# A change to a kernel

A Trainium2 kernel in raw Bass. Each change is traced through the code before it is run; then its result is given, and at the end why.

## The inputs

From the reference program:

~~~python
kernel_name = 'mk_conv_seq_d2_conv_nchw512_r4_d43c47'
~~~

The reference program's inputs, by name, type and shape:

~~~text
x: float32 [2, 128, 56, 56]
L0_conv_w_qs: float32 [128, 128]
L0_conv_b_qs: float32 [128]
L0_conv_w_vs: float32 [128, 128]
L0_conv_b_vs: float32 [128]
L0_conv_mix_w: float32 [2, 16]
L0_conv_w_out: float32 [128, 128]
L0_conv_bn_gamma: float32 [128]
L0_conv_bn_beta: float32 [128]
L1_conv_gamma: float32 [1, 128, 1, 1]
L1_conv_w_qkv: float32 [384, 128]
L1_conv_w_out: float32 [128, 128]
L1_conv_cpb_w0: float32 [32, 2]
L1_conv_cpb_b0: float32 [32]
L1_conv_cpb_w1: float32 [32, 32]
L1_conv_cpb_b1: float32 [32]
L1_conv_cpb_w2: float32 [8, 32]
L1_conv_cpb_b2: float32 [8]
~~~

## The kernel

This version passes the check below. Parts that the changes do not touch are left out, as marked.

~~~python
import numpy as np
import concourse.bass as bass
from concourse import mybir
from contextlib import ExitStack
F32, F16, BF16 = mybir.dt.float32, mybir.dt.float16, mybir.dt.bfloat16
ALU, ACT, AX = mybir.AluOpType, mybir.ActivationFunctionType, mybir.AxisListType
NB, C, H, W = 2, 128, 56, 56
N = H * W
HP = H // 2
NP = HP * HP
QB = 8 * W
ROWS8 = H // 8
QT = 2 * W
TILES = QB // QT
QT0 = 128
HD = 16
D = 2 * H - 1
DR = D + 1
TROWS = 4
TC = TROWS * D
ROUNDS = DR // (4 * TROWS)
BROWS = H + 7
MROWS = H + 6
SPLIT = 31
HALF = NP // 2
INV_BN = float(np.float32(1.0) / np.sqrt(np.float32(1.0 + 1e-5)))
LN_EPS = 1e-5
MAXROW = 48
QW, KW, VW, OW, BV, BQ, BK, WG = 0, 256, 512, 576, 704, 768, 770, 772
C_ID, C_SEL, C_FLIP, C_ONE, C_QM, C_KM, C_MEAN, C_EPS, CW = 0, 128, 132, 188, 189, 191, 193, 321, 322
S_W0Y, S_W0X, S_W1, S_W2, S_B0, S_B1, S_B2, S_WQ, S_BQ, S_GBN, S_BETA, S_GLN, SW = (
    0, 128, 256, 384, 512, 513, 514, 515, 643, 644, 645, 646, 647)
B_SUM, B_MEAN, B_LOG, B_TOP, B_EXP, B_DEN, B_GBN, BW = 0, 2, 4, 20, 28, 44, 52, 53
A_Q, A_K, A_QM, A_KM, AW = 0, 2, 4, 6, 8
NET = [(step - depth, depth) for step in range(ROUNDS + 2) for depth in (2, 1, 0) if 0 <= step - depth < ROUNDS]
NET_HIDDEN = [layer for layer in NET if layer[1] < 2]
RING, RING0, PV = 3, 4, 7
PRE, POST = 14, 16
GROUPS0, GROUPS1 = 4, 2
FIRST1 = NB * GROUPS0 * ROWS8
class Unit:
# ... lines 42 to 57 left out
    def queries(self, t):
        return QT0 // 2 if self.u == ROWS8 - 1 and t == 3 else QT0
UNITS = [Unit(i) for i in range(FIRST1 + NB * GROUPS1 * ROWS8)]
BASE = [0]
for unit in UNITS:
    BASE.append(BASE[-1] + unit.tiles)
STEPS = [(unit, kt) for unit in UNITS for kt in range(unit.tiles)]
LAST = len(STEPS)
class Plan:
    def __init__(self):
        self.pairs = {(s, w): [] for s in range(-PRE, LAST + POST) for w in "ab"}
        self.jobs = {(s, w): [] for s in range(-PRE, LAST + POST) for w in "ab"}
        self.deal_pairs()
        self.place_jobs()
        self.number()
    def start(self, i):
        return BASE[i] if i >= 0 else -7
    def window(self, unit):
        first, end = self.start(unit.i - 1) - 1, BASE[unit.i] - 1
        if not unit.biased and 0 < unit.u < ROWS8 - 1:
            return (first, end - 1) if unit.u % 2 else (first - 1, end)
        return first - (not unit.biased and unit.u > 0), end
    def deal_pairs(self):
        for unit in UNITS:
            places = [(s, w) for s in range(*self.window(unit)) for w in "ab"]
            for k, what in enumerate(unit.work):
                self.pairs[places[k * len(places) // len(unit.work)]].append((unit, k, *what))
    def place_jobs(self):
# ... lines 86 to 89 left out
        for unit in UNITS:
# ... lines 91 to 94 left out
            if unit.biased:
                put(BASE[i] - 10 if i > FIRST1 else BASE[i] - 1, "a", "s", i, 0)
                put(BASE[i] - 1, "a", "s", i, 1)
            else:
                put(BASE[i] - 1, "a", "s", i, 0)
            put(BASE[i + 1] + (8 if i >= FIRST1 else 7), "b", "o", i)
        for n in range(len(NET)):
            put(n, "b", "n", n)
        put(2, "a", "x", 0)
        put(4, "a", "x", 1)
        for group in range(1, len(UNITS) // ROWS8):
            first = UNITS[group * ROWS8]
            if not first.biased:
                at = BASE[first.i - 3]
                put(at, "b", "k", group, 0, 0)
                put(at + 2, "b", "k", group, 1, 0)
                put(at + 4, "b", "v", group, 0)
                continue
            before = range(BASE[first.i - 4], BASE[first.i - 2] + UNITS[first.i - 2].tiles - 3)
            todo = [("k", group, n, p) for n in range(7) for p in range(2)] + [("v", group, m) for m in range(4)]
            for k, job in enumerate(todo):
                put(before[k * len(before) // len(todo)], "b", *job)
        for b in range(NB):
            first = FIRST1 + b * GROUPS1 * ROWS8
            steps = range(BASE[first - 6], BASE[first - 4])
            for n in range(7):
                at = steps[2 * n * len(steps) // 14]
                put(at, "b", "m", b, n)
                put(at + 1, "b", "w", b, n)
    def number(self):
        self.ring, self.nth = {}, {}
        self.order, count = [], {}
        for s in range(-PRE, LAST + POST):
            for w in "ab":
                for unit, k, p, t, c in self.pairs[s, w]:
                    for r in range(2):
                        self.add(("c", unit.i, k, r), count)
                for job in self.jobs[s, w]:
                    self.add(job, count)
    def add(self, job, count):
        self.ring[job] = len(self.order)
        kind = "stack" if job[0] in "qk" else job[0]
        self.nth[job] = count.get(kind, 0)
        count[kind] = self.nth[job] + 1
        self.order.append(job)
    def last(self, kind, match):
        return max(self.nth[j] + 1 for j in self.order if j[0] in kind and match(j))
PLAN = Plan()
def bank_of(job):
    return RING0 + PLAN.ring[job] % RING
def build(nc, x, small, mixes, consts, wg0, wg1, out):
    ctx = ExitStack()
    with ctx:
        def sb(name, shape, dt=F32):
            return ctx.enter_context(nc.sbuf_tensor(name, shape, dt))
        def sem(name):
            return ctx.enter_context(nc.semaphore(name))
        src = [sb(f"src{b}", [C, N]) for b in range(NB)]
        xacc = sb("xacc", [C, NB * N])
        cst = sb("cst", [128, CW])
        sml = sb("sml", [128, SW])
        bar = sb("bar", [128, BW])
# ... lines 157 to 176 left out
        rden = sb("rden", [QT, 4, TILES])
# ... lines 178 to 183 left out
        P = ctx.enter_context(nc.psum_tensor("P", [128, 8, 512], F32))
# ... lines 185 to 196 left out
        t_hi = nc.dram_tensor("t_hi", (8, DR * D), F16)
        t_lo = nc.dram_tensor("t_lo", (8, DR * D), F16)
        t_bf = nc.dram_tensor("t_bf", (8, DR * D), BF16)
        g_bias = nc.dram_tensor("g_bias", (8, QT, D * W), F16)
        g_max = nc.dram_tensor("g_max", (8, QT, (D - 1) * W), BF16)
        d_den = nc.dram_tensor("d_den", (4, QB), F32)
        d_rden = nc.dram_tensor("d_rden", (4, QB), F32)
# ... lines 204 to 228 left out
        q_flat = q_stack[:, :, :].rearrange("k a n -> k (a n)")
        mean = cst[:, C_MEAN:C_MEAN + 128]
        IDLE0 = PLAN.last("k", lambda j: j[1] < NB * GROUPS0)
        def key_columns(group, p, n, rows):
            return keys[group % 2][rows, p, n * 512:(n + 1) * 512].rearrange("k (a c) -> k a c", c=64)[:, :, 0:W]
        def stack_source(job):
            if job[0] == "q":
                unit = UNITS[job[1]]
                return src[unit.b][:, unit.u * QB:(unit.u + 1) * QB], job[2], QB
            first = UNITS[job[1] * ROWS8]
            if first.biased:
                return src[first.b][:, job[2] * QB:(job[2] + 1) * QB], job[3], QB
            return pooled[first.b][:, job[2] * HALF:(job[2] + 1) * HALF], 0, HALF
        def group_of(job):
            return UNITS[job[1]].group if job[0] in "qso" else job[1]
        def is_biased(group):
            return group >= NB * GROUPS0
        def loads(group):
            nth = group // 2 + 1
            return 16 * (5 * min(nth, NB * GROUPS0 // 2) + max(0, nth - NB * GROUPS0 // 2))
        def load_group(eng, group):
            k = group % 2
            if is_biased(group):
                eng.dma_start(wg[k][:, :], wg1[(group - NB * GROUPS0) % GROUPS1]).then_inc(wg_loaded[k], 16)
                return
            packed = wg0[group % GROUPS0]
            eng.dma_start(wg[k][:, :], packed).then_inc(wg_loaded[k], 16)
            for s in range(4):
                p, r = s // 2, s % 2
                eng.dma_start(quarter[k][32 * s:32 * s + 24, :], packed[64 * r:64 * r + 24, BQ + p:BK + p + 1])\
                    .then_inc(wg_loaded[k], 16)
        block = ctx.enter_context(nc.Block())
        @block.sync
        def _(sp):
            sp.dma_start(cst[:, :], consts).then_inc(small_loaded, 16)
            sp.dma_start(src[0][:, :], x[0]).then_inc(x_loaded[0], 16)
            sp.dma_start(sml[:, :], small).then_inc(small_loaded, 16)
# ... lines 266 to 291 left out
            def stage_max(i, p):
                unit = UNITS[i]
                rows = g_max[4 * unit.g + 2 * p:4 * unit.g + 2 * p + 2, :, unit.u * QB:unit.u * QB + MROWS * W]
                sp.dma_start(mstage[0:QT, p, :, :], rows.rearrange("s p n -> p s n")).then_inc(mbias_in[p], 16)
            def stage_rows(i, lo, hi, arrived):
                unit = UNITS[i]
                rows = g_bias[4 * unit.g:4 * unit.g + 4, :, unit.u * QB + lo * W:unit.u * QB + hi * W]
                sp.dma_start(bstage[0:QT, :, lo * W:hi * W], rows.rearrange("s p n -> p s n")).then_inc(arrived, 16)
# ... lines 300 to 305 left out
            for i in range(FIRST1 - 1, len(UNITS)):
                k = i - FIRST1
                if i >= FIRST1 and k:
                    sp.wait_ge(lower_free, k)
                    stage_rows(i, 0, SPLIT, lower_in)
                if i + 2 < len(UNITS):
                    sp.wait_ge(neg_made[0], FIRST1 + k + 2)
                    stage_max(i + 2, 0)
                if i >= FIRST1 and i + 1 < len(UNITS):
                    sp.wait_ge(upper_free, k + 1)
                    stage_rows(i + 1, SPLIT, BROWS, upper_in)
                if i + 2 < len(UNITS):
                    sp.wait_ge(neg_made[1], k + 2)
                    stage_max(i + 2, 1)
                if i > FIRST1 and UNITS[i - 1].g == GROUPS1 - 1:
                    unit = UNITS[i - 1]
                    sp.wait_ge(added, i)
# ... lines 323 to 330 left out
        def _(pool):
            G = nc.gpsimd
# ... lines 333 to 339 left out
            G.iota(pos[:, 0, :], pattern=[[1, DR]], base=-(H - 1), channel_multiplier=0,
                   allow_small_or_imprecise_dtypes=True).then_inc(pos_made, 1)
            G.memset(vals0[0], 1.0)
            G.memset(vals0[1], 1.0).then_inc(cleared, 1)
            def scale_weights(group):
                k = group % 2
                pool.wait_ge(wg_loaded[k], loads(group))
                if is_biased(group):
                    qb, kb, n = wg[k][:, BQ:BQ + 2], wg[k][:, BK:BK + 2], 2
                    qm, km, one = (cst[:, c:c + 1] for c in (C_QM + 1, C_KM + 1, C_ONE))
                    G.tensor_scalar(wg[k][:, KW:KW + 256], wg[k][:, KW:KW + 256], HD ** -0.5, None, ALU.mult)
                else:
# ... lines 352 to 360 left out
            def weigh_output(group):
                first = UNITS[group * ROWS8]
                k, at = group % 2, 2 * first.g + first.b
                pool.wait_ge(pi_made, 1)
                G.tensor_scalar(wg[k][:, OW:OW + 128], wg[k][:, OW:OW + 128], pi[:, at:at + 1], None, ALU.mult)\
                    .then_inc(wout_ready, 1)
# ... lines 367 to 414 left out
            for unit in UNITS:
# ... lines 416 to 420 left out
                if i == FIRST1 + 1:
# ... lines 422 to 426 left out
                    pool.wait_ge(cleared, 5)
                if unit.u == 1 and 1 <= unit.group < len(UNITS) // ROWS8 - 1:
                    pool.wait_ge(yproj, unit.group * ROWS8)
                    load_group(pool, unit.group + 1)
# ... lines 431 to 435 left out
        def _(pe):
            mm = nc.tensor.matmul
            def free(job):
                n = PLAN.ring[job] - RING
# ... lines 440 to 459 left out
                elif last[1] == 0:
                    pe.wait_ge(pi_act, 1)
                else:
                    pe.wait_ge(pi_dve, 1)
            def first_pass(unit, k, p, t, c):
                if k == 0:
                    group = unit.group
                    pe.wait_ge(stacked, 1 + max(PLAN.nth["q", unit.i, int(unit.biased)],
                                                PLAN.last("k", lambda j: j[1] == group) - 1))
                elif not unit.biased and (p, t, c) == (1, 3, 0) and unit.u < ROWS8 - 1:
                    pe.wait_ge(stacked, 1 + PLAN.nth["q", unit.i + 1, 0])
                for r in range(2):
                    job = ("c", unit.i, k, r)
                    free(job)
                    if unit.biased:
                        o = P[0:QT, bank_of(job), 0:QB]
                        rows = slice(64 * r, 64 * r + 48)
                        mm(o.rearrange("q (a n) -> q a n", n=W), q_stack[rows, 2 * (unit.i % 2) + p, t * QT:(t + 1) * QT],
                           key_columns(unit.group, p, c, rows), start=True, stop=True).then_inc(scores_made, 1)
                    else:
                        h = 2 * p + r
                        rows = slice(32 * h, 32 * h + 24)
                        at, size = unit.slot * QB + unit.tile0 + t * QT0, unit.queries(t)
                        mm(P[0:size, bank_of(job), 0:HALF], q_flat[rows, at:at + size],
                           keys0[unit.group % 2][rows, c * HALF:(c + 1) * HALF], start=True, stop=True)\
                            .then_inc(scores_made, 1)
            def scores(s, p):
                unit, kt = STEPS[s]
                n = 2 * s + p
                if n >= 2:
                    pe.wait_ge(exp_done, n - 1)
                if kt == 0:
                    pe.wait_ge(shifted, 1 + PLAN.nth["s", unit.i, p if unit.biased else 0])
                for r in range(2):
                    if unit.biased:
                        rows = slice(64 * r, 64 * r + 49)
                        mm(P[:, 2 * p + r, 0:QB], keys[unit.group % 2][rows, p, kt * 128:(kt + 1) * 128],
                           q_two[unit.i % 2][rows, p, :], start=True, stop=False, skip_group_check=True)
                    else:
                        rows = slice(32 * (2 * p + r), 32 * (2 * p + r) + 25)
                        last = mm(P[0:QT, 2 * p + r, 0:QB], keys0[unit.group % 2][rows, kt * QT:(kt + 1) * QT],
                                  q_two[unit.i % 2][rows, 0, :], start=True, stop=True, skip_group_check=True)
                if not unit.biased:
                    last.then_inc(st_made, 1)
            def biases(s, p):
                unit, kt = STEPS[s]
                nth = unit.i - FIRST1 + 1
                if kt == 0 and p == 0:
                    pe.wait_ge(upper_in, 16 * nth)
                if H - 2 - 2 * kt in (SPLIT - 1, SPLIT - 2) and p == 0:
                    pe.wait_ge(lower_in, 16 * nth)
                for r in range(2):
                    for e in range(2):
                        at = (H - 1 - 2 * kt - e) * W
                        last = mm(P[64 * e:64 * e + W, 2 * p + r, 0:QB], flip[:, :],
                                  bstage[0:QT, 2 * p + r, at:at + QB], start=False, stop=True, skip_group_check=True)
                last.then_inc(st_made, 1)
            def values(s):
                unit, kt = STEPS[s]
                pe.wait_ge(exp_done, 2 * s + 2)
                if kt == 0:
                    pe.wait_ge(vals_made, PLAN.last("v", lambda j: j[1] == unit.group))
                    if unit.i:
                        pe.wait_ge(sums_made, unit.i)
                kr = unit.keys
                table = vals[unit.group % 2] if unit.biased else vals0[unit.group % 2]
                for h in range(4):
                    last = mm(P[32 * h:32 * h + HD + 1, PV, 0:QB], table[0:kr, kt, h, :], probs[0:kr, s % 3, h, :],
                              start=kt == 0, stop=kt == unit.tiles - 1, skip_group_check=True)
                    if h == 0 and unit.biased and kt == 16:
                        last.then_inc(upper_free, 1)
                    if h == 0 and unit.biased and kt == unit.tiles - 1:
                        last.then_inc(lower_free, 1)
                last.then_inc(pv_done, 1)
            def project(job):
                tokens, p, width = stack_source(job)
                group = group_of(job)
                first = UNITS[group * ROWS8]
                c = "qk".index(job[0])
                if first.biased:
                    at = (QW, KW)[c] + 128 * p
                    weights = wg[group % 2][:, at:at + 128]
                else:
                    weights = narrow[group % 2][:, c, :, :].rearrange("c s j -> c (s j)")
                pe.wait_ge(wg_ready, group + 1)
                if first.biased:
                    pe.wait_ge(ln_done, ROWS8 * (first.b + 1))
                elif job[0] == "k":
                    pe.wait_ge(pooled_made, first.b + 1)
                else:
                    pe.wait_ge(x_loaded[first.b], 16)
                free(job)
                mm(P[:, bank_of(job), 0:width], weights, tokens, start=True, stop=True)\
                    .then_inc(proj_made, 1)
            def project_values(job):
                _, group, m = job
                first = UNITS[group * ROWS8]
                if first.biased:
                    pe.wait_ge(ln_done, ROWS8 * (first.b + 1))
                else:
                    pe.wait_ge(pooled_made, first.b + 1)
                free(job)
                tokens = src[first.b] if first.biased else pooled[first.b]
                for slot in range(7):
                    for e in range(2 if first.biased else 1):
                        rows = W if first.biased else QT
                        at = (7 * m + slot) * QT + e * W
                        last = mm(P[64 * e:64 * e + rows, bank_of(job), 64 * slot:64 * slot + 64], tokens[:, at:at + rows],
                                  wg[group % 2][:, VW:VW + 64], start=True, stop=True)
                last.then_inc(vproj, 1)
            def turn_maxima(job):
                _, i, p = job
                unit = UNITS[i]
                pe.wait_ge(neg_made[p], 1 + (i - FIRST1 if p else i))
                free(job)
                bank = bank_of(job)
                slot = 2 * (i % 2) + p if unit.biased else unit.slot
                mm(P[:, bank, 0:QB], eye16[:, :], q_stack[:, slot, :], start=True, stop=False, skip_group_check=True)
                if unit.biased:
                    for t in range(TILES):
                        last = mm(P[:, bank, t * QT:(t + 1) * QT], negmax1[:, p, t, :], ident, start=False, stop=True,
                                  skip_group_check=True)
                else:
                    if unit.tile0:
                        mm(P[:, bank, 0:QT0 // 2], negmax0[:, (i - 1) % 2, 3, :], eye16[:, QT0 // 2:QT0], start=False,
                           stop=True, skip_group_check=True)
                    for t in range(unit.wide):
                        size, at = unit.queries(t), unit.tile0 + t * QT0
                        width = min(size, QB - at)
                        last = mm(P[:, bank, at:at + width], negmax0[0:size, i % 2, t, :], eye16[0:size, 0:width],
                                  start=False, stop=True, skip_group_check=True)
                last.then_inc(neg_turned, 1)
            def project_out(job):
                _, j = job
                unit = UNITS[j]
                if not unit.biased:
                    pe.wait_ge(wout_ready, unit.group + 1)
                pe.wait_ge(scaled_made, j + 1)
                free(job)
                mm(P[:, bank_of(job), 0:QB], wg[unit.group % 2][:, OW:OW + 128], scaled[:, :], start=True, stop=True)\
                    .then_inc(yproj, 1)
            def network(job):
                n = job[1]
                r, depth = NET[n]
                o = P[:, bank_of(job), 0:TC]
                if depth:
                    pe.wait_ge(net_dve, NET_HIDDEN.index((r, depth - 1)) + 1)
                    free(job)
                    w = (S_W1, S_W2)[depth - 1]
                    mm(o, sml[:, w:w + 128], lots[:, 2 + depth, 0:TC], start=True, stop=True).then_inc(net_mm, 1)
                else:
                    pe.wait_ge(pos_steps, 4)
                    free(job)
                    o = o.rearrange("h (a c) -> h a c", c=D)
                    rows = posq[:, 4 * r:4 * r + 4].unsqueeze(2).broadcast_to([128, TROWS, D])
                    mm(o, sml[:, S_W0Y:S_W0Y + 128], rows, start=True, stop=False)
                    mm(o, sml[0:1, S_W0X:S_W0X + 128], pos[0:1, 4, 0:D].unsqueeze(1).broadcast_to([1, TROWS, D]),
                       start=False, stop=True).then_inc(net_mm, 1)
            def mixture(job):
                bank = bank_of(job)
                if job[1] == 0:
                    pe.wait_ge(sums_of_x, 2)
                    free(job)
                    mm(P[:, bank, 0:2], sml[:, S_WQ:S_WQ + 128], bar[:, B_SUM:B_SUM + 2], start=True, stop=True)\
                        .then_inc(pi_mm, 1)
                else:
                    pe.wait_ge(mix_loaded, 16)
                    pe.wait_ge(pi_act, 1)
                    free(job)
                    for k in range(8):
                        last = mm(P[:, bank, 2 * k:2 * k + 2], mix[:, 128 * k:128 * k + 128], bar[:, B_MEAN:B_MEAN + 2],
                                  start=True, stop=True)
                    last.then_inc(pi_mm, 1)
            def moment(job):
                kind, b, n = job
                if kind == "m":
                    pe.wait_ge(added, GROUPS0 * ROWS8 * (b + 1))
                    free(job)
                    mm(P[:, bank_of(job), 0:QB], mean, xacc[:, b * N + n * QB:b * N + (n + 1) * QB], start=True, stop=True)\
                        .then_inc(ln_mean, 1)
                else:
                    pe.wait_ge(ln_sq, ROWS8 * b + n + 1)
                    free(job)
                    mm(P[:, bank_of(job), 0:QB], mean, lnt[:, 0, :], start=True, stop=True).then_inc(ln_var, 1)
            def beside(s, w):
                for job in PLAN.jobs[s, w]:
                    if job[0] in "qk":
                        project(job)
                    elif job[0] == "v":
                        project_values(job)
                    elif job[0] == "s":
                        turn_maxima(job)
                    elif job[0] == "o":
                        project_out(job)
                    elif job[0] == "n":
                        network(job)
                    elif job[0] == "x":
                        mixture(job)
                    else:
                        moment(job)
            pe.wait_ge(small_loaded, 32)
            pe.wait_ge(cleared, 1)
            for s in range(-PRE, LAST + POST):
                inside = 0 <= s < LAST
                biased = inside and STEPS[s][0].biased
                for p, w in enumerate("ab"):
                    if biased:
                        for pair in PLAN.pairs[s, w]:
                            first_pass(*pair)
                    if inside:
                        scores(s, p)
                    if biased:
                        biases(s, p)
                    else:
                        for pair in PLAN.pairs[s, w]:
                            first_pass(*pair)
                    beside(s, w)
                if 1 <= s <= LAST:
                    values(s - 1)
        @block.scalar
        def _(act):
            A = nc.scalar.activation
            act.wait_ge(small_loaded, 32)
            def residual(b):
                act.wait_ge(x_loaded[b], 16)
                A(xacc[:, b * N:(b + 1) * N], src[b][:, :], ACT.Identity, bias=sml[:, S_BETA:S_BETA + 1]).then_inc(xacc_made, 1)
            act.wait_ge(pos_steps, 1)
            A(pos[:, 2, :], pos[:, 1, :], ACT.Ln, bias=1.0).then_inc(logs_made, 1)
            def exponentials(s, p):
                unit, kt = STEPS[s]
                kr = unit.keys
                act.wait_ge(st_made, 2 * s + p + 1)
                if p == 0 and s >= 3:
                    act.wait_ge(pv_done, s - 2)
                A(probs[0:kr, s % 3, 2 * p:2 * p + 2, :], P[0:kr, 2 * p:2 * p + 2, 0:QB], ACT.Exp).then_inc(exp_done, 1)
            def high_part(job):
                _, p, width = stack_source(job)
                group, n = group_of(job), PLAN.nth[job]
                k, c = group % 2, "qk".index(job[0])
                act.wait_ge(proj_made, n + 1)
                if n >= 2:
                    act.wait_ge(stacked, n - 1)
                bias = biases[k][:, (A_QM, A_KM)[c] + p:(A_QM, A_KM)[c] + p + 1]
                if is_biased(group):
                    mask = cst[:, (C_QM, C_KM)[c] + 1:(C_QM, C_KM)[c] + 2]
                else:
                    mask = marks[:, 2 * c:2 * c + 1]
                A(high[:, n % 2, 0:width], P[:, bank_of(job), 0:width], ACT.Identity, bias=bias, scale=mask)\
                    .then_inc(high_made, 1)
            def shift(job):
                _, i, p = job
                act.wait_ge(neg_turned, PLAN.nth[job] + 1)
                A(q_two[i % 2][:, p, :], P[:, bank_of(job), 0:QB], ACT.Copy).then_inc(shifted, 1)
            def network(job):
                n = job[1]
                r, depth = NET[n]
                act.wait_ge(net_mm, n + 1)
                if r and depth < 2:
                    act.wait_ge(net_dve, NET_HIDDEN.index((r - 1, depth)) + 1)
                elif r:
                    act.wait_ge(table_made, 3 * r)
                b = (S_B0, S_B1, S_B2)[depth]
                A(lots[:, depth, 0:TC], P[:, bank_of(job), 0:TC], ACT.Identity, bias=sml[:, b:b + 1]).then_inc(net_act, 1)
            def mixture(job):
                if job[1] == 0:
                    act.wait_ge(pi_mm, 1)
                    A(bar[:, B_MEAN:B_MEAN + 2], P[:, bank_of(job), 0:2], ACT.Identity, bias=sml[:, S_BQ:S_BQ + 1],
                      scale=1.0 / N).then_inc(pi_act, 1)
                else:
                    act.wait_ge(pi_dve, 4)
                    A(bar[:, B_EXP:B_EXP + 16], bar[:, B_LOG:B_LOG + 16], ACT.Exp).then_inc(pi_act, 1)
            def moment(job):
                kind, b, n = job
                nth = ROWS8 * b + n
                if kind == "m":
                    act.wait_ge(ln_cent, nth + 1)
                    if nth:
                        act.wait_ge(ln_var, nth)
                    A(lnt[:, 0, :], src[b][:, n * QB:(n + 1) * QB], ACT.Square).then_inc(ln_sq, 1)
                else:
                    act.wait_ge(ln_var, nth + 1)
                    if nth:
                        act.wait_ge(ln_done, nth)
                    A(lnt[:, 1, :], P[:, bank_of(job), 0:QB], ACT.Ln, bias=cst[:, C_EPS:C_EPS + 1]).then_inc(ln_own, 1)
                    act.wait_ge(ln_own, nth + 1)
                    A(lnt[:, 1, :], lnt[:, 1, :], ACT.Exp, scale=-0.5).then_inc(ln_inv, 1)
            def beside(s, w):
                for job in PLAN.jobs[s, w]:
                    if job[0] in "qk":
                        high_part(job)
                    elif job[0] == "s":
                        shift(job)
                    elif job[0] == "n":
                        network(job)
                    elif job[0] == "x":
                        mixture(job)
                    elif job[0] in "mw":
                        moment(job)
            for s in range(-PRE, LAST + POST):
                for p, w in enumerate("ab"):
                    if 0 <= s < LAST:
                        exponentials(s, p)
                    if p == 0 and s - 1 in BASE[1:]:
                        j = BASE.index(s - 1) - 1
                        act.wait_ge(pv_done, s - 1)
                        if j >= 2:
                            act.wait_ge(scaled_made, j - 1)
                        A(sums[j % 2][:, :], P[:, PV, 0:QB], ACT.Copy).then_inc(sums_made, 1)
                    beside(s, w)
                if s in (1, 6):
                    residual(s // 6)
        @block.vector
        def _(dve):
            V = nc.vector
            def pool_source(b):
                img = src[b][:, :].rearrange("c (y x) -> c y x", x=W)
                px = pooled[b].rearrange("c (y x) -> c y x", x=HP)
                own = pool_steps[0]
                dve.wait_ge(x_loaded[b], 16)
                V.tensor_tensor(tall, img[:, :, 0::2], img[:, :, 1::2], ALU.add).then_inc(own, 1)
                dve.wait_ge(own, 1)
                V.tensor_tensor(tall[:, :, 1:HP], tall[:, :, 1:HP], img[:, :, 1:W - 2:2], ALU.add).then_inc(own, 1)
                dve.wait_ge(own, 2)
                V.tensor_tensor(px, tall[:, 0::2, :], tall[:, 1::2, :], ALU.add).then_inc(own, 1)
                dve.wait_ge(own, 3)
                V.tensor_tensor(px[:, 1:HP, :], px[:, 1:HP, :], tall[:, 1:H - 2:2, :], ALU.add).then_inc(own, 1)
                dve.wait_ge(own, 4)
                V.tensor_scalar(pooled[b], pooled[b], 1.0 / 9.0, None, ALU.mult).then_inc(own, 1)
                dve.wait_ge(own, 5)
                V.tensor_scalar(px[:, 0, :], px[:, 0, :], 1.5, None, ALU.mult).then_inc(own, 1)
                dve.wait_ge(own, 6)
                V.tensor_scalar(px[:, :, 0], px[:, :, 0], 1.5, None, ALU.mult).then_inc(pooled_made, 1)
            def first_pass(unit, k, p, t, c):
                if unit.biased and (t, c) == (0, 0):
                    dve.wait_ge(mbias_in[p], 16 * (unit.i - FIRST1 + 1))
                for r in range(2):
                    job = ("c", unit.i, k, r)
                    settle_stacks(PLAN.ring[job] - RING)
                    dve.wait_ge(scores_made, PLAN.nth[job] + 1)
                    if unit.biased:
                        end = (2 * t + H - 1 - 8 * c) * W + W - 1
                        bias = mstage[0:QT, p, r, end:end - QB:-1] if end >= QB else mstage[0:QT, p, r, end::-1]
                        V.tensor_tensor_reduce(out=junk[:, PLAN.nth[job] % 4, :], in0=P[0:QT, bank_of(job), 0:QB], in1=bias, scale=1.0,
                                               scalar=-3.0e38, op0=ALU.add, op1=ALU.max,
                                               accum_out=maxes1[:, p, t, r, c:c + 1]).then_inc(max_done, 1)
                    else:
                        size = unit.queries(t)
                        V.tensor_reduce(out=maxes0[0:size, unit.i % 2, t, 2 * p + r, c:c + 1],
                                        in_=P[0:size, bank_of(job), 0:HALF], op=ALU.max, axis=AX.X).then_inc(max_done, 1)
                if unit.biased and k + 1 in (len(unit.work) // 2, len(unit.work)):
                    dve.wait_ge(max_done, PLAN.nth["c", unit.i, k, 1] + 1)
                    if unit.i > FIRST1:
                        dve.wait_ge(neg_turned, PLAN.nth["s", unit.i - 1, p] + 1)
                    V.tensor_reduce(out=negmax1[:, p, :, 48::64], in_=maxes1[:, p, :, :, :], op=ALU.max, axis=AX.X,
                                    negate=True).then_inc(neg_made[p], 1)
                elif not unit.biased and k + 1 == len(unit.work):
                    dve.wait_ge(max_done, PLAN.nth["c", unit.i, k, 1] + 1)
                    if unit.i:
                        dve.wait_ge(neg_turned, PLAN.nth["s", unit.i - 1, 0] + 1)
                    n = unit.wide
                    V.tensor_reduce(out=negmax0[:, unit.i % 2, 0:n, 24::32], in_=maxes0[:, unit.i % 2, 0:n, :, :],
                                    op=ALU.max, axis=AX.X, negate=True).then_inc(neg_made[0], 1)
            def stack(job):
                _, p, width = stack_source(job)
                group, n = group_of(job), PLAN.nth[job]
                k = group % 2
                bank = P[:, bank_of(job), 0:width]
                rest = high[:, n % 2, 0:width]
                dve.wait_ge(high_made, n + 1)
                if job[0] == "q":
                    unit = UNITS[job[1]]
                    slot = 2 * (unit.i % 2) + p if unit.biased else unit.slot
                    o, bias = q_stack[:, slot, :], biases[k][:, A_Q + p:A_Q + p + 1]
                else:
                    bias = biases[k][:, A_K + p:A_K + p + 1]
                    if is_biased(group):
                        dve.wait_ge(cleared, 3 if k == 0 else 5)
                        o = key_columns(group, p, job[2], slice(0, 128))
                        bank, rest = (a.rearrange("k (a c) -> k a c", c=W) for a in (bank, rest))
                    else:
                        o = keys0[k][:, job[2] * HALF:(job[2] + 1) * HALF]
                V.scalar_tensor_tensor(out=o, in0=bank, scalar=bias, in1=rest, op0=ALU.add, op1=ALU.add)\
                    .then_inc(stacked, 1)
            waiting = []
            def settle_stacks(n):
                while waiting and PLAN.ring[waiting[0]] <= n:
                    job = waiting.pop(0)
                    if job[0] in "qk":
                        stack(job)
                    elif job[0] == "w":
                        normed(job)
                    elif job[0] == "n":
                        network(job)
                    else:
                        mixture_end()
            def place_values(job):
                _, group, m = job
                biased, k = UNITS[group * ROWS8].biased, group % 2
                dve.wait_ge(vproj, PLAN.nth[job] + 1)
                if biased:
                    dve.wait_ge(cleared, 3 if k == 0 else 5)
                for e in range(2 if biased else 1):
                    size = W if biased else QT
                    rows = slice(64 * e, 64 * e + size)
                    table = vals[k] if biased else vals0[k]
                    last = V.tensor_tensor(
                        table[rows, 7 * m:7 * m + 7, :, 0:HD],
                        P[rows, bank_of(job), 0:448].rearrange("k (a s d) -> k a s d", s=4, d=HD),
                        wg[k][rows, BV:BV + 64].rearrange("k (s d) -> k s d", d=HD).unsqueeze(1)
                        .broadcast_to([size, 7, 4, HD]), ALU.add)
                last.then_inc(vals_made, 1)
            def add_up(job):
                _, j = job
                unit = UNITS[j]
                dve.wait_ge(yproj, j + 1)
                if unit.u == 0 and not unit.biased:
                    dve.wait_ge(xacc_made, unit.b + 1)
                at = unit.b * N + unit.u * QB
# ... lines 878 to 899 left out
            def mixture_begin(job):
                dve.wait_ge(pi_mm, 2)
                V.tensor_copy(bar[:, B_LOG:B_LOG + 16], P[:, bank_of(job), 0:16]).then_inc(pi_dve, 1)
                dve.wait_ge(pi_dve, 1)
                V.tensor_tensor(bar[:, B_TOP:B_TOP + 8], bar[:, own], bar[:, partner], ALU.max).then_inc(pi_dve, 1)
                dve.wait_ge(pi_dve, 2)
                V.tensor_tensor(bar[:, own], bar[:, own], bar[:, B_TOP:B_TOP + 8], ALU.subtract).then_inc(pi_dve, 1)
                V.tensor_tensor(bar[:, partner], bar[:, partner], bar[:, B_TOP:B_TOP + 8], ALU.subtract).then_inc(pi_dve, 1)
            def mixture_end():
                dve.wait_ge(pi_act, 2)
                V.tensor_tensor(bar[:, B_DEN:B_DEN + 8], bar[:, B_EXP:B_EXP + 8], bar[:, B_EXP + 8:B_EXP + 16], ALU.add)\
                    .then_inc(pi_dve, 1)
                dve.wait_ge(pi_dve, 5)
                V.reciprocal(bar[:, B_TOP:B_TOP + 8], bar[:, B_DEN:B_DEN + 8]).then_inc(pi_dve, 1)
                dve.wait_ge(pi_dve, 6)
                V.tensor_tensor(pi[:, :], bar[:, B_EXP:B_EXP + 8], bar[:, B_TOP:B_TOP + 8], ALU.mult).then_inc(pi_made, 1)
            def centre(job):
                _, b, n = job
                dve.wait_ge(ln_mean, ROWS8 * b + n + 1)
                V.tensor_tensor(src[b][:, n * QB:(n + 1) * QB], xacc[:, b * N + n * QB:b * N + (n + 1) * QB],
                                P[:, bank_of(job), 0:QB], ALU.subtract).then_inc(ln_cent, 1)
            def normed(job):
                _, b, n = job
                cols = slice(n * QB, (n + 1) * QB)
                dve.wait_ge(ln_inv, ROWS8 * b + n + 1)
                V.scalar_tensor_tensor(out=src[b][:, cols], in0=src[b][:, cols], scalar=sml[:, S_GLN:S_GLN + 1],
                                       in1=lnt[:, 1, :], op0=ALU.mult, op1=ALU.mult).then_inc(ln_done, 1)
            def beside(s, w):
                for job in PLAN.jobs[s, w]:
                    settle_stacks(PLAN.ring[job] - RING)
                    if job[0] in "qkwn":
                        waiting.append(job)
                    elif job[0] == "v":
                        place_values(job)
                    elif job[0] == "o":
                        add_up(job)
                    elif job[0] == "m":
                        centre(job)
                    elif job == ("x", 1):
                        mixture_begin(job)
                        waiting.append(job)
            V.memset(P[:, PV, :], 0.0)
            V.memset(negmax0[:, :, :, :], 0.0)
            V.memset(negmax1[:, :, :, :], 0.0)
            dve.wait_ge(small_loaded, 32)
            V.tensor_copy(flip[:, :], cst[0:QT, C_FLIP:C_FLIP + W])
            V.tensor_copy(eye16[:, :], cst[:, C_ID:C_ID + 128])
            V.tensor_scalar(bar[:, B_GBN:B_GBN + 1], sml[:, S_GBN:S_GBN + 1], INV_BN, None, ALU.mult)
            pool_source(0)
# ... lines 949 to 952 left out
            for s in range(-PRE, LAST + POST):
# ... lines 954 to 963 left out
                if s == -2:
# ... lines 965 to 972 left out
                    last.then_inc(pos_steps, 1)
                for j in (j for j in range(len(UNITS)) if s == BASE[j + 1] + 3):
                    dve.wait_ge(den_in, 16 * (j + 1))
                    V.reciprocal(rden[:, :, :], den[:, :, :]).then_inc(rden_made, 1)
            settle_stacks(len(PLAN.order))
def kernel(**inputs):
# ... lines 979 to 1046 left out
    arrays = {"in_x": a['x'].reshape(NB, C, N), "in_small": small, "in_mixes": mixes.reshape(128, 1024),
              "in_consts": consts, "in_wg0": wg0, "in_wg1": wg1}
    nc = _bacc.Bacc("TRN2", target_bir_lowering=False, num_devices=1)
    args = [nc.dram_tensor(n, v.shape, _mybir.dt.from_np(v.dtype), kind="ExternalInput").ap() for n, v in arrays.items()]
    args.append(nc.dram_tensor("out_0", (NB, C, N), _mybir.dt.float32, kind="ExternalOutput").ap())
# ... lines 1052 to 1055 left out
~~~

## The check

Each version is built for the chip and then run in the instruction-level simulator with its race detector on. The run must end, and the outputs must be finite and agree with the reference within bounds. A version can fail by a data race, a semaphore race, a deadlock, NaN or inf, wrong values, a read of memory that it has not written, or a refusal by the build. The simulator fills memory that was never written with NaN and refuses most reads of bytes that still belong to an earlier tile.

## Change 1, to the kernel above

~~~diff
--- before.py
+++ after.py
@@ -657,6 +657,8 @@
                         mixture(job)
                     else:
                         moment(job)
+            def fill():
+                mm(P[:, PV, QB:QB + 64], mean, cst[:, 0:64], start=True, stop=True, skip_group_check=True)
             pe.wait_ge(small_loaded, 32)
             pe.wait_ge(cleared, 1)
             for s in range(-PRE, LAST + POST):
@@ -673,6 +675,8 @@
                     else:
                         for pair in PLAN.pairs[s, w]:
                             first_pass(*pair)
+                        if inside and s - 1 not in BASE[1:]:
+                            fill()
                     beside(s, w)
                 if 1 <= s <= LAST:
                     values(s - 1)
~~~

### Trace

1. The diff, in order.
   - Hunk 1 defines `fill()`: a TensorE matmul into `P[:, PV, QB:QB + 64]`, which is bank 7, columns 448 to 511, all 128 partitions. It reads `mean` (`cst[:, 193:321]`) and `cst[:, 0:64]`, with `start=True, stop=True, skip_group_check=True` and no increment.
   - Hunk 2 calls it in the `else` branch of the step loop (unbiased or outside) once per half `p`, under `inside and s - 1 not in BASE[1:]`, after the pairs and before `beside`.

2. Operands. The stationary operand is [128, 128], the moving one [128, 64], the output [128, 64]. QB = 8*56 = 448 and 448 + 64 = 512, so the output ends exactly at the bank's 2 KiB. `consts` fills `cst` by DMA, and `pe.wait_ge(small_loaded, 32)` needs both small loads. The operands are legal and written.

3. Does `fill` race the vector engine's `V.memset(P[:, PV, :], 0.0)`? The first `fill` is at s = 0, p = 0, after `scores(0, 0)`. That call waits `shifted`, raised by the scalar engine after `neg_turned`, which follows `neg_made[0]` from a vector instruction much later in its FIFO than the memset. The chain closes this.

4. Does `fill` collide with the scalar read `A(sums[j % 2][:, :], P[:, PV, 0:QB], ACT.Copy)`? Take unit j ending before step e = BASE[j + 1].
   - The last `values(e - 1)` is issued at the end of loop step e, and the read waits `pv_done` >= e, at loop step e + 1.
   - At loop step e + 1, s - 1 = e is in `BASE[1:]`, so both fills are skipped.
   - `values(e)` then has kt == 0 and waits `sums_made` >= j + 1 before its matmuls, and the fills of step e + 2 follow it in PE order.
   - The fills of step e come before `values(e - 1)`, whose completion the read waits for.
   No bank conflict arises here; the guard is exactly right for this.

5. What does `start=True` do to the accumulation already in bank 7? The deciding lines are in `values`: four matmuls into `P[32 * h:32 * h + HD + 1, PV, 0:QB]` with `start=kt == 0, stop=kt == unit.tiles - 1`. One group per quadrant therefore stays open over all key tiles of a unit, across loop steps. The Trainium skill's PSUM page states that a first matmul clears the written bits over the whole 2 KiB bank times the quadrants it writes, not only over its own columns, and leaves the data. `fill` spans 128 partitions, so it clears all four quadrants of bank 7, columns 0 to 447 included.

6. First trips for unit 0 (BASE[0] = 0).
   - Loop s = 0: two fills; no `values` yet.
   - Loop s = 1: s - 1 = 0 and `BASE[1:]` does not hold 0, so there are two fills; then `values(0)`, kt = 0, `start=True` overwrites and sets the bits.
   - Loop s = 2: two fills clear the bits of bank 7; then `values(1)`, kt = 1, `start=False`, finds clear bits and overwrites. The kt = 0 product is lost.

7. Middle and last trips. The 784 pooled keys in tiles of QT = 112 make 7 tiles. Loop s = 4 repeats the loss for kt = 3. At s = 7, two fills precede `values(6)`, kt = 6, which overwrites again. Bank 7 then holds only the last tile's products, including the denominator row. In later units the guard skips the fills only before kt = 0, where a start follows anyway, so every kt >= 1 loses its predecessors.

8. Could anything restore the sum? No instruction copies `PV` between tiles; the only read printed is the `sums` copy after the last tile. The same page warns that no error is raised in this case, and `skip_group_check=True` is set on both `fill` and `values`. `project_values` also starts several times in one bank, but each of those matmuls is a complete group, so nothing is lost there.

9. Are the results finite? The denominators become partial sums of exponentials over 112 keys instead of 784, positive in ordinary cases; the normalising code is left out. Attention becomes a softmax over the last 112 keys, finite but far from the reference. The biased groups issue no fill, yet they take `xacc` built from these outputs.

10. Weighing. `fill` adds no semaphore, so no wait count moves; orderings and operands close in steps 2 to 4. The cleared written bits are certain on every schedule, since PE issue order fixes them. The forecast is finite wrong values.

Verdict before the run: it gives wrong values (chance of passing: 4 in 100).

### Result

The version produced NaN or inf.

~~~text
NonfiniteError: rden has 3 nonfinite elements, 0.16741071428571427%
~~~

## Trying a fix

Steps 5 to 7 found it: `fill` with `start=True` clears bank 7's written bits. Step 9's positive denominators fail here: 3 of `rden`'s 112*4*4 = 1792 elements, 0.1674%, are nonfinite, likely reciprocals of underflowed sums. `fill` must not clear bits; bank 7 has spare columns.

~~~diff
--- before.py
+++ after.py
@@ -659,5 +659,5 @@
                         moment(job)
             def fill():
-                mm(P[:, PV, QB:QB + 64], mean, cst[:, 0:64], start=True, stop=True, skip_group_check=True)
+                mm(P[:, PV, QB:QB + 64], mean, cst[:, 0:64], start=False, stop=True, skip_group_check=True)
             pe.wait_ge(small_loaded, 32)
             pe.wait_ge(cleared, 1)
~~~

With `start=False` the matmul touches only columns 448 to 511, so the sums in columns 0 to 447 survive every tile. Those spare columns hold zeros from the memset, and no printed line reads them; each unit's kt = 0 start clears their bits, so they stay small. Semaphores and order are unchanged. The remaining risk is a complaint about a first `fill` without an open group, which `skip_group_check=True` and the same pattern in `biases` make unlikely. Chance of passing: 90 in 100.

The patched version passed the check.

The run confirms that the patched version passes the check; it was not run on a chip. The patch cures the fault: every fill stays, with its place and operands, and nothing is given up. One reading in the forecast is false: `biases` does not show the pattern of a first `fill` without an open group, since its `start=False` matmuls follow `scores`, which opens theirs with "start=True, stop=False".

## Why change 1 failed

The Trainium skill's PSUM page states the rule that decides the case: a first matmul clears the written bits of the whole 2 KiB bank on every quadrant it writes. Before the change only `values` issued matmuls into bank 7, with one group per quadrant, so no foreign start fell between its tiles. By the same page a chip would lose the same partial sums with no error; not run.

The trace in hindsight. Steps 5 to 8 reached the real cause, and their bank, columns and step order recount correctly, with one slip. Step 7 says that every kt >= 1 loses its predecessors, but the last tile of the last unbiased unit is issued in a biased step without fills, so it still adds to the tile before it. Step 9's count of 112 keys carries the same slip: that unit sums its last two tiles, 224 keys. The step that misled the forecast is step 9, with "positive in ordinary cases" and "finite but far from the reference"; step 10 took its forecast of finite wrong values from it.

Step 9 treated the result as a softmax over 112 keys, as though the shift came from those keys. The printed code says otherwise. `first_pass` reduces the scores of each `HALF` block into `maxes0`, the final `V.tensor_reduce(out=negmax0[...], ..., negate=True)` takes the maximum over all of them, and `turn_maxima` with `shift` puts it into `q_two` before `ACT.Exp`. Only the tile holding the maximum is sure of an exponential near 1. With that tile overwritten, nothing keeps the denominator above zero. The lines that carry `sums` to `den` are left out, so the zero denominator is inferred from this code and from the message that names `rden`.

Following the lost sum to `V.reciprocal` would have shown that one underflowed denominator is enough for a nonfinite result. The score spread is not printed, so the number of such elements could not be foreseen, but the risk could.

To carry over. When a matmul with `start=True` is added to a PSUM bank, check for accumulation groups still open in that bank on any quadrant that the matmul writes, even in other columns. If a softmax denominator loses terms while its shift still uses the maximum over all keys, check whether the denominator can reach zero before the reciprocal and before forecasting finite values.
